# A change to a kernel

A Trainium2 kernel in Tile. Each change is traced through the code before it is run; then its result is given, and at the end why.

## The inputs

From the reference program:

~~~python
kernel_name = 'mk_flamingo_gated_d2_seqx_r2_d0c4ad'
~~~

The reference program's inputs, by name, type and shape:

~~~text
x: float32 [4, 1024, 1024]
ctx_2048: float32 [4, 1024, 1024]
g_xattn: float32 [2]
g_ffn: float32 [2]
L0_ffn_weight: float32 [1024, 1024]
L0_ffn_norm_weight: float32 [1024]
L1_ffn_router_w: float32 [1024, 8]
L1_ffn_Wa: float32 [8, 1024, 128]
L1_ffn_Wb: float32 [8, 128, 1024]
~~~

## The kernel

This version passes the check below. Parts that the changes do not touch are left out, as marked.

~~~python
import math
from contextlib import ExitStack
import concourse.bass as bass
import concourse.tile as tile
from concourse import bass_isa, mybir
from concourse.ap import dram_disjoint_views
from concourse.masks import make_identity, make_upper_triangular
from concourse._compat import with_exitstack
F32 = mybir.dt.float32
BF16 = mybir.dt.bfloat16
I32 = mybir.dt.int32
U32 = mybir.dt.uint32
AF = mybir.ActivationFunctionType
ALU = mybir.AluOpType
AX = mybir.AxisListType
RED = bass_isa.ReduceOp
PSUM = bass.MemoryType.PSUM
DRAM = bass.MemoryType.DRAM
P = 128
D = 1024
NB = D // P
HALF = 512
NE = 8
TOP_K = 2
NC = 2 * NE
ORDERED = {
    mybir.EngineType.PE, mybir.EngineType.DVE, mybir.EngineType.Activation, mybir.EngineType.Pool,
}
W_COL, K_COL, B_COL, XW = D, D + 2, D + 3, D + 4
LN_EPS = 1e-5
FP8_MAX = 448.0
ACT_EPS = 1e-4
W_EPS = 1e-6
RMS_EPS = 1e-6
SCALE_EPS = 1e-5
QP = 127.0
QN = -128.0
NORM_EPS = 1e-12
MAGIC = 1.5 * 2.0**23
# ... lines 40 to 56 left out
):
    nc = tc.nc
    B, S, _ = x.shape
    NT = B * S // P
    TPB = S // P
# ... lines 62 to 64 left out
    const = ctx.enter_context(tc.tile_pool(name="const", bufs=1))
    small = ctx.enter_context(tc.tile_pool(name="small", bufs=3))
    dram = ctx.enter_context(tc.tile_pool(name="dram", bufs=1, space=DRAM))
    ident = const.tile([P, P], F32, name="ident")
    make_identity(nc, ident)
    ident16 = const.tile([P, P], BF16, name="ident16")
    make_identity(nc, ident16)
    neg_half = const.tile([P, 1], F32, name="neg_half")
    nc.gpsimd.memset(neg_half, -0.5)
    half_c = const.tile([P, 1], F32, name="half_c")
    nc.gpsimd.memset(half_c, 0.5)
    neg_magic = const.tile([P, 1], F32, name="neg_magic")
    nc.gpsimd.memset(neg_magic, -MAGIC)
    gates = const.tile([P, 4], F32, name="gates")
    nc.sync.dma_start(gates[:, 0:2], g_xattn.partition_broadcast(P))
    nc.sync.dma_start(gates[:, 2:4], g_ffn.partition_broadcast(P))
    tg = const.tile([P, 4], F32, name="tg")
    nc.scalar.activation(tg, gates, AF.Tanh)
    tg_x0, tg_x1, tg_f0, tg_f1 = (tg[:, i : i + 1] for i in range(4))
    wb_sb = const.tile([P, NE, D], F32, name="wb_sb")
    gamma_sb = wb_sb[:, NE // 2, :]
    nc.sync.dma_start(gamma_sb, gamma.partition_broadcast(P))
    mean_all = const.tile([P, NT], F32, name="mean_all")
    a_all = const.tile([P, NT], F32, name="a_all")
    amax_all = const.tile([P, NT], F32, name="amax_all")
# ... lines 90 to 92 left out
    w_scale = const.tile([P, 1], F32, name="w_scale")
    NTOK = NT * P
    LIST = NTOK // P
    NROW = NC * LIST
    NS = (NTOK + (NE - 1) * (P - 1)) // P
    NU = 2 * NS
    LATE = 3
    EARLY = 12
    assert EARLY <= ((NT - LATE) * P - (NE - 1) * (P - 1)) // P
    x3_dram = dram.tile([NTOK + 1, XW], F32, name="x3")
    x4_dram = dram.tile([NTOK + 1, D], F32, name="x4")
    APART = 8
    list_dram = dram.tile([NROW + 1, P * APART], I32, name="lists")
    x1_dram = [dram.tile([P, D], F32, name=f"x1_{t}", tag=f"x1_{t}") for t in range(NT)]
    def power(dst, src, exponent):
        nc.gpsimd.tensor_tensor(dst, src, exponent, ALU.pow)
    def mean_var(src, name):
        st = small.tile([P, 2, 6], F32, tag="st", name=f"st_{name}")
        for j in range(2):
            nc.vector.bn_stats(st[:, j, :], src[:, j * HALF : (j + 1) * HALF])
        mv = small.tile([P, 2], F32, tag="mv", name=f"mv_{name}")
        nc.vector.bn_aggr(mv, st.rearrange("p a b -> p (a b)"))
        return mv
    def rsqrt_var(mv, name):
        ve = small.tile([P, 1], F32, tag="ve", name=f"ve_{name}")
        nc.vector.tensor_scalar(ve, mv[:, 1:2], LN_EPS, None, ALU.add)
        rstd = small.tile([P, 1], F32, tag="rstd", name=f"rstd_{name}")
        power(rstd, ve, neg_half)
        return rstd
    def normalize(dst, src, mv, rstd, name, scale=1.0):
        if scale != 1.0:
            k = small.tile([P, 1], F32, tag="lnk", name=f"lnk_{name}")
            nc.vector.tensor_scalar(k, rstd, scale, None, ALU.mult)
        else:
            k = rstd
        nb = small.tile([P, 1], F32, tag="lnb", name=f"lnb_{name}")
        nc.vector.tensor_scalar(nb, mv[:, 0:1], k, -1.0, ALU.mult, ALU.mult)
        nc.scalar.activation(dst, src, AF.Identity, bias=nb, scale=k)
    def cols(k):
        return slice(k * P, (k + 1) * P)
    with ExitStack() as s1:
        w1 = s1.enter_context(tc.tile_pool(name="w1", bufs=2))
        wqp = s1.enter_context(tc.tile_pool(name="wqp", bufs=4))
        ps_t = s1.enter_context(tc.tile_pool(name="ps_t", bufs=2, space=PSUM))
        ps_m = s1.enter_context(tc.tile_pool(name="ps_m", bufs=3, space=PSUM))
# ... lines 138 to 140 left out
        NH = HALF // P
        SPLIT = 5
        def junk():
            return wb_sb[:, 7, :]
        def total(src, name, mean=None, func=AF.Copy):
            tot = small.tile([P, 1], F32, tag=f"tot{func == AF.Copy}", name=f"tot_{name}")
            if mean is None:
                nc.scalar.activation(junk(), src, func, accum_out=tot)
            else:
                nc.scalar.activation(junk(), src, func, bias=mean, scale=-1.0, accum_out=tot)
            return tot
        class Fp8:
            def scales(self, amax, eps):
                name = self.name
                safe = small.tile([P, NB], F32, tag=f"safe{name[0]}", name=f"safe_{name}")
                nc.vector.tensor_scalar(safe, amax, eps, None, ALU.max)
                self.up = small.tile([P, NB], F32, tag=f"up{name[0]}", name=f"up_{name}")
                nc.vector.reciprocal(self.up, safe)
                nc.vector.tensor_scalar(self.up, self.up, FP8_MAX, None, ALU.mult)
                self.lift = small.tile([P, NB], F32, tag=f"lift{name[0]}", name=f"lift_{name}")
                nc.vector.tensor_scalar(self.lift, self.up, FP8_LIFT, None, ALU.mult)
                self.down = small.tile([P, NB], F32, tag=f"down{name[0]}", name=f"down_{name}")
                nc.vector.tensor_scalar(self.down, safe, 1.0 / FP8_MAX, None, ALU.mult)
            def round(self, src, size):
                name = self.name
                k16 = w1.tile([P, D], BF16, tag="k16", name=f"k16_{name}")
# ... lines 167 to 171 left out
                y = w1.tile([P, D], F32, tag="y", name=f"y8_{name}")
# ... lines 173 to 177 left out
                self.q = w1.tile([P, D], BF16, tag=f"q{name[0]}", name=f"q8_{name}")
                nc.vector.tensor_tensor(self.q, y, k16, ALU.subtract)
            def dequantize(self, dst, blocks):
                for k in blocks:
                    nc.scalar.activation(
                        dst[:, k, :], self.q[:, cols(k)], AF.Copy,
                        scale=self.down[:, k : k + 1],
                    )
        class Media(Fp8):
            def __init__(self, t):
                self.t, self.name = t, f"w{t}"
            def load(self):
                self.c = w1.tile([P, D], F32, tag="c", name=f"c_{self.t}", bufs=3)
                nc.sync.dma_start(self.c, vr[self.t])
            def range(self):
                rmax = small.tile([P, NB], F32, tag="rmaxw", name=f"rmax_{self.name}")
                nc.vector.tensor_reduce(
                    rmax, self.c.rearrange("p (b k) -> p b k", k=P), AX.X, ALU.max,
                    apply_absolute_value=True,
                )
                self.amax = small.tile([P, NB], F32, tag="bmax", name=f"bmax_{self.name}")
                nc.gpsimd.partition_all_reduce(self.amax, rmax, P, RED.max)
            def magnitude(self):
                self.size = w1.tile([P, D], BF16, tag="sizew", name=f"size_{self.name}")
                nc.scalar.activation(self.size, self.c, AF.Abs)
            def quantize(self):
                self.scales(self.amax, W_EPS)
                self.round(self.c, self.size)
                b, hf, j = self.t // TPB, self.t % TPB // NH, self.t % NH
                if j == 0:
                    wqs[b, hf] = wqp.tile([P, NB, HALF], F32, tag="wq", name=f"wq_{b}_{hf}")
                self.dst = wqs[b, hf][:, :, cols(j)]
                for k in range(SPLIT, NB):
                    nc.vector.tensor_scalar(
                        self.dst[:, k, :], self.q[:, cols(k)], self.down[:, k : k + 1], None,
                        ALU.mult,
                    )
            def store(self):
                self.dequantize(self.dst, range(SPLIT))
        class Rows(Fp8):
            def __init__(self, t):
                self.t, self.name = t, f"x{t}"
            def load(self):
                self.x = w1.tile([P, D], F32, tag="x", name=f"x_{self.t}", bufs=6)
                nc.sync.dma_start(self.x, xr[self.t])
            def sum(self):
                self.tot = total(self.x, f"a{self.t}")
            def mean(self):
                self.mu = small.tile([P, 1], F32, tag="mua", name=f"mu_a{self.t}")
                nc.vector.tensor_scalar(self.mu, self.tot, 1.0 / D, None, ALU.mult)
            def square(self):
                self.tot2 = total(self.x, f"b{self.t}", self.mu, AF.Square)
            def variance(self):
                ve = small.tile([P, 1], F32, tag="vea", name=f"ve_a{self.t}")
                nc.vector.tensor_scalar(ve, self.tot2, 1.0 / D, LN_EPS, ALU.mult, ALU.add)
                self.rstd = small.tile([P, 1], F32, tag="rstda", name=f"rstd_a{self.t}")
                power(self.rstd, ve, neg_half)
            def normalize(self):
                t = self.t
                nb = small.tile([P, 1], F32, tag="nba", name=f"nb_a{t}")
                nc.vector.tensor_scalar(nb, self.mu, self.rstd, -1.0, ALU.mult, ALU.mult)
                self.h = w1.tile([P, D], F32, tag="h", name=f"h_{t}")
                nc.scalar.activation(self.h, self.x, AF.Identity, bias=nb, scale=self.rstd)
                self.size = w1.tile([P, D], BF16, tag="sizex", name=f"size_{self.name}")
                nc.scalar.activation(self.size, self.x, AF.Abs, bias=nb, scale=self.rstd)
            def range(self):
                self.amax = small.tile([P, NB], F32, tag="amaxx", name=f"amax_{self.name}")
                nc.vector.tensor_reduce(
                    self.amax, self.h.rearrange("p (b k) -> p b k", k=P), AX.X, ALU.max,
                    apply_absolute_value=True,
                )
            def quantize(self):
                self.scales(self.amax, ACT_EPS)
                self.round(self.h, self.size)
            def restore(self):
                self.hd = w1.tile([P, NB, P], F32, tag="hd", name=f"hd_{self.t}")
                self.dequantize(self.hd, range(NB))
            def transpose(self):
                self.pt = []
                for g in range(2):
                    pt = ps_t.tile([P, 4, P], F32, tag="pt", name=f"ptx_{self.t}_{g}")
                    for j in range(4):
                        nc.tensor.transpose(pt[:, j, :], self.hd[:, 4 * g + j, :], ident)
                    self.pt.append(pt)
            def take(self):
                self.hT = w1.tile([P, NB, P], F32, tag="hT", name=f"hT_{self.t}")
                for g in range(2):
                    nc.scalar.copy(self.hT[:, 4 * g : 4 * g + 4, :], self.pt[g])
            def product(self, hf):
                if hf == 0:
                    self.pm = ps_m.tile([P, D], F32, tag="mm", name=f"mm_{self.t}")
                wq = wqs[self.t // TPB, hf]
                for k in range(NB):
                    nc.tensor.matmul(
                        self.pm[:, hf * HALF : (hf + 1) * HALF], self.hT[:, k, :], wq[:, k, :],
                        start=(k == 0), stop=(k == NB - 1),
                    )
            def residual(self):
                t = self.t
                self.x1 = w1.tile([P, D], F32, tag="x1", name=f"x1s_{t}")
                tot = small.tile([P, 1], F32, tag="totr", name=f"tot_r{t}")
                nc.vector.scalar_tensor_tensor(
                    self.x1, self.pm, tg_x0, self.x, ALU.mult, ALU.add, accum_out=tot
                )
                nc.sync.dma_start(x1_dram[t], self.x1)
                self.mean1 = mean_all[:, t : t + 1]
                nc.vector.tensor_scalar(self.mean1, tot, 1.0 / D, None, ALU.mult)
            def spread(self):
                self.tot3 = total(self.x1, f"c{self.t}", self.mean1, AF.Square)
                self.far = w1.tile([P, D], F32, tag="far", name=f"far_{self.t}", bufs=1)
                nc.scalar.activation(
                    self.far, self.x1, AF.Abs, bias=self.mean1, scale=-1.0
                )
            def factor(self):
                t = self.t
                va = small.tile([P, 1], F32, tag="va", name=f"va_{t}")
                nc.vector.tensor_scalar(
                    va, self.tot3, (1.0 + RMS_EPS) / D, RMS_EPS * LN_EPS, ALU.mult, ALU.add
                )
                power(a_all[:, t : t + 1], va, neg_half)
            def extreme(self):
                t = self.t
                um = small.tile([P, 1], F32, tag="um", name=f"um_{t}")
                u = wb_sb[:, 5, :]
                nc.vector.tensor_tensor_reduce(
                    u, self.far, gamma_abs, 1.0, 0.0, ALU.mult, ALU.max, um
                )
                nc.vector.tensor_tensor(
                    amax_all[:, t : t + 1], um, a_all[:, t : t + 1], ALU.mult
                )
        raw = []
        part = small.tile([P, NB], F32, tag="wpart", name="wpart", bufs=1)
        w_inv = small.tile([P, 1], F32, tag="winv", name="w_inv", bufs=1)
        def load_linear(hf):
            w = wqp.tile([P, NH, D], F32, tag="wq", name=f"w0_{hf}")
            nc.sync.dma_start(
                w, w_t[hf * HALF : (hf + 1) * HALF, :].rearrange("(j p) o -> p j o", p=P)
            )
            raw.extend(w[:, j, :] for j in range(NH))
        def ternary_sum(j):
            nc.scalar.activation(junk(), raw[j], AF.Abs, accum_out=part[:, j : j + 1])
        def ternary_scale():
            tot = small.tile([P, 1], F32, tag="wtot", name="wtot", bufs=1)
            nc.vector.tensor_reduce(tot, part, AX.X, ALU.add)
            tot_all = small.tile([P, 1], F32, tag="wtota", name="wtota", bufs=1)
            nc.gpsimd.partition_all_reduce(tot_all, tot, P, RED.add)
            nc.vector.tensor_scalar(
                w_scale, tot_all, 1.0 / (D * D), SCALE_EPS, ALU.mult, ALU.max
            )
            nc.vector.reciprocal(w_inv, w_scale)
        def ternary_block(j):
            w = raw[j]
            nc.vector.tensor_scalar(w, w, w_inv, 1.0, ALU.mult, ALU.min)
            nc.vector.tensor_scalar(w, w, -1.0, MAGIC, ALU.max, ALU.add)
            nc.scalar.activation(w0T[:, j, :], w, AF.Identity, bias=neg_magic)
        rows = [Rows(t) for t in range(NT)]
        media_t = [Media(t) for t in range(NT)]
        def at(items, t):
            return items[t] if 0 <= t < len(items) else None
        def step(t):
            near, new, ahead, past = (at(rows, t + i) for i in (1, 2, 3, -1))
            m, mp, mn = (at(media_t, t + TPB + i) for i in (0, -1, 2))
            rows[t].product(0)
            if past:
                past.residual()
            if near:
                near.restore()
            if m:
                m.range()
            if mp and t:
                mp.store()
            if m:
                m.magnitude()
            if new:
                new.range()
            if ahead:
                ahead.sum()
            if past:
                past.spread()
            if new:
                new.quantize()
            if near:
                near.transpose()
                near.take()
            rows[t].product(1)
            if ahead:
                ahead.mean()
                ahead.square()
            if past:
                past.factor()
            if m:
                m.quantize()
            if ahead:
                ahead.variance()
            if past:
                past.extreme()
            if ahead:
                ahead.normalize()
            if at(rows, t + 4):
                rows[t + 4].load()
            if mn:
                mn.load()
            last = t - (NT - TPB)
            if last in (0, 1):
                load_linear(last)
            if 1 <= last < 5:
                ternary_sum(2 * last - 2)
                ternary_sum(2 * last - 1)
            if last == 5:
                ternary_scale()
            if 5 <= last:
                for j in range(3 * (last - 5), min(3 * (last - 4), NB)):
                    ternary_block(j)
        def stats(r):
            r.sum()
            r.mean()
            r.square()
            r.variance()
            r.normalize()
        with tc.manual_schedule(engines=ORDERED):
            rows[0].load()
# ... lines 399 to 413 left out
            for t in range(1, TPB):
# ... lines 415 to 421 left out
                if t == 2:
                    stats(rows[1])
                elif t == 3:
                    rows[2].load()
                    rows[3].load()
                elif t == 5:
                    rows[1].range()
                    rows[1].quantize()
# ... lines 430 to 436 left out
    rowmax = small.tile([P, 1], F32, tag="rowmax", name="rowmax", bufs=1)
    nc.vector.tensor_reduce(rowmax, amax_all, AX.X, ALU.max)
    a_scale = const.tile([P, 1], F32, name="a_scale")
    nc.gpsimd.partition_all_reduce(a_scale, rowmax, P, RED.max)
    nc.vector.tensor_scalar(a_scale, a_scale, SCALE_EPS, None, ALU.max)
    to_q = const.tile([P, 1], F32, name="to_q")
    nc.vector.reciprocal(to_q, a_scale)
    nc.vector.tensor_scalar(to_q, to_q, QP, None, ALU.mult)
    aq_all = const.tile([P, NT], F32, name="aq_all")
    nc.vector.tensor_scalar(aq_all, a_all, to_q, None, ALU.mult)
    f0_scale = const.tile([P, 1], F32, name="f0_scale")
    nc.vector.tensor_scalar(f0_scale, a_scale, 1.0 / QP, w_scale, ALU.mult, ALU.mult)
    nc.vector.tensor_tensor(f0_scale, f0_scale, tg_f0, ALU.mult)
    before = const.tile([P, P], BF16, name="before")
    make_upper_triangular(nc, before, float(APART), diag=False)
    steps16 = const.tile([P, P], BF16, name="steps16")
    nc.gpsimd.memset(steps16, float(APART))
    unit_i = const.tile([P, NU], I32, name="unit_i")
    nc.gpsimd.iota(unit_i, pattern=[[1, NU]], base=0, channel_multiplier=0)
    unit_f = const.tile([P, NU], F32, name="unit_f")
    nc.vector.tensor_copy(unit_f, unit_i)
    class_f = unit_f[:, 0:NC]
    token = const.tile([P, NT], I32, name="token")
    nc.gpsimd.iota(token, pattern=[[P, NT]], base=0, channel_multiplier=1)
    seen = const.tile([P, NC], BF16, name="seen")
    nc.gpsimd.memset(seen, 0.0)
    wts = ctx.enter_context(tc.tile_pool(name="wts", bufs=1))
    wa_sb = wts.tile([P, NE, NB, P], F32, name="wa_sb")
    wr_sb = wts.tile([P, NB, NE], F32, name="wr_sb")
    eT_x = wts.tile([P, 2 * 4, XW], F32, name="eT_x")
# ... lines 467 to 472 left out
    w2 = ctx.enter_context(tc.tile_pool(name="w2", bufs=2))
    ps_s = ctx.enter_context(tc.tile_pool(name="ps_s", bufs=2, space=PSUM))
    ps_t = ctx.enter_context(tc.tile_pool(name="ps_t2", bufs=1, space=PSUM))
    ps_v = ctx.enter_context(tc.tile_pool(name="ps_v", bufs=2, space=PSUM))
    ps_a = ctx.enter_context(tc.tile_pool(name="ps_a", bufs=1, space=PSUM))
    nowhere = w2.tile([P, P * APART], I32, tag="kv", name="nowhere")
# ... lines 479 to 482 left out
    zero = w2.tile([P, XW], F32, tag="x", name="zero", bufs=6)
# ... lines 484 to 488 left out
    def late(t):
        return int(t >= NT - LATE)
    xs, kvs, qs, vTs = {}, {}, {}, {}
    def load_rows(t):
        xs[t] = w2.tile([P, XW], F32, tag="x", name=f"y_{t}", bufs=6)
        nc.sync.dma_start(xs[t][:, 0:D], x1_dram[t])
    def load_keys(t):
        kvs[t] = w2.tile([P, D], F32, tag="kv", name=f"kv_{t}")
        nc.sync.dma_start(kvs[t], mr[t])
    def load_values(t):
        vTs[t] = w2.tile([P, NB, P], F32, tag="vT", name=f"vT_{t}")
        nc.sync.dma_start(vTs[t].rearrange("p k j -> p (k j)"), vr[t])
    def load_router():
        nc.sync.dma_start(wr_sb, w_router.rearrange("(k p) e -> p k e", p=P))
    def load_expert(e):
        nc.sync.dma_start(wa_sb[:, e, :, :], wa[e].rearrange("(k p) r -> p k r", p=P))
    def halves(hf):
        return slice(hf * HALF, (hf + 1) * HALF)
    class BitLinear:
        def __init__(self, t):
            self.t, self.x = t, xs[t][:, 0:D]
        def scale(self):
            t = self.t
            self.u = wb_sb[:, 5, :]
            nc.vector.scalar_tensor_tensor(
                self.u, self.x, mean_all[:, t : t + 1], gamma_sb, ALU.subtract, ALU.mult
            )
        def clip(self):
            t = self.t
            nc.vector.tensor_scalar(
                self.u, self.u, aq_all[:, t : t + 1], QP, ALU.mult, ALU.min
            )
        def quantize(self):
            nc.vector.tensor_scalar(self.u, self.u, QN, MAGIC, ALU.max, ALU.add)
            self.q = q16
            nc.scalar.activation(self.q, self.u, AF.Identity, bias=neg_magic)
        def transpose(self):
            self.pt = ps_t.tile([P, NB, P], BF16, tag="pt", name=f"ptq_{self.t}")
            for k in range(NB):
                nc.tensor.transpose(self.pt[:, k, :], self.q[:, k * P : (k + 1) * P], ident16)
            self.qT = qT16.rearrange("p (k j) -> p k j", k=NB)
            nc.scalar.copy(self.qT, self.pt)
        def product(self, hf):
            cols = halves(hf)
            po = ps_a.tile([P, HALF], F32, tag="acc", name=f"f0_{self.t}_{hf}")
            for k in range(NB):
                nc.tensor.matmul(
                    po, self.qT[:, k, :], w0T[:, k, cols],
                    start=(k == 0), stop=(k == NB - 1),
                )
            self.po = po
        def add(self, hf):
            cols = halves(hf)
            nc.vector.scalar_tensor_tensor(
                self.x[:, cols], self.po, f0_scale, self.x[:, cols], ALU.mult, ALU.add
            )
        def moments(self):
            self.mv = mean_var(self.x, f"c{self.t}")
            self.rstd = rsqrt_var(self.mv, f"c{self.t}")
        def offset(self):
            t = self.t
            self.k = small.tile([P, 1], F32, tag="lnk", name=f"lnk_c{t}")
            nc.vector.tensor_scalar(self.k, self.rstd, 1.0 / math.sqrt(P), None, ALU.mult)
            self.nb = small.tile([P, 1], F32, tag="lnb", name=f"lnb_c{t}")
            nc.vector.tensor_scalar(self.nb, self.mv[:, 0:1], self.k, -1.0, ALU.mult, ALU.mult)
        def queries(self):
            t = self.t
            qs[t] = w2.tile([P, D], F32, tag="q", name=f"q_{t}")
            nc.scalar.activation(qs[t], self.x, AF.Identity, bias=self.nb, scale=self.k)
    class Softmax:
        def __init__(self, t, mb):
            self.t, self.mb, self.name = t, mb, f"{t}_{mb}"
        def scores(self):
            t, mb, kv = self.t, self.mb, kvs[self.t]
            sc = ps_s.tile([P, D], F32, tag="sc", name=f"sc_{self.name}")
# ... lines 564 to 568 left out
            nmax = small.tile([P, 1], F32, tag="nmax", name=f"nmax_{self.name}")
            nc.vector.tensor_reduce(nmax, sc, AX.X, ALU.max, negate=True)
            self.rden = small.tile([P, 1], F32, tag="rden", name=f"rden_{self.name}")
            self.e = w2.tile([P, D], F32, tag="e", name=f"e_{self.name}", bufs=3)
            self.den = small.tile([P, 1], F32, tag="den", name=f"den_{self.name}")
            nc.scalar.activation(self.e, sc, AF.Exp, bias=nmax, accum_out=self.den)
        def total(self):
            nc.vector.reciprocal(self.rden, self.den)
        def weights(self):
            nc.scalar.activation(self.e, self.e, AF.Copy, scale=self.rden)
        def turn(self):
            t, hf, j = self.t, self.mb // 4, self.mb % 4
            if j == 0:
                sq = w2.tile([P, 4, XW], F32, tag="sq", name=f"sq_{t}_{hf}")
# ... lines 583 to 600 left out
        def cross(self):
            t, j = self.t, self.mb % 4
            if j == 0:
                eT = w2.tile([P, 4, XW], F32, tag="sq", name=f"eT_{t}")
# ... lines 605 to 608 left out
            pts = [
                pool.tile([P, 4, P], F32, tag=tag, name=f"pt_e_{self.name}_{tag}")
                for pool, tag in ((ps_t, "pt"), (ps_a, "acc"))
            ]
            for g, pt in enumerate(pts):
                for i in range(4):
                    k = 4 * g + i
                    nc.tensor.transpose(pt[:, i, :], self.e[:, k * P : (k + 1) * P], ident)
            nc.scalar.copy(eT[:, 0:4, j, :], pts[0])
            nc.vector.tensor_copy(eT[:, 4:8, j, :], pts[1])
    def crossed(t, mb):
        return t == NT - 1 and mb >= 4
    sqs, eTs, avs = {}, {}, {}
    def attend(t, hf, piece):
        if piece == 0:
            avs[t] = ps_v.tile([P, HALF], F32, tag="av", name=f"av_{t}_{hf}")
# ... lines 625 to 634 left out
    def attended(t, hf):
        cols, x = halves(hf), xs[t]
        nc.vector.scalar_tensor_tensor(
            x[:, cols], avs[t], tg_x1, x[:, cols], ALU.mult, ALU.add
        )
    class Route:
        def __init__(self, t):
            self.t, self.x = t, xs[t]
        def moments(self):
            t = self.t
            self.mv = mean_var(self.x, f"d{t}")
            ve = small.tile([P, 1], F32, tag="ve", name=f"ve_d{t}")
# ... lines 647 to 649 left out
            self.nrm = small.tile([P, 1], F32, tag="nrm", name=f"nrm_{t}")
# ... lines 651 to 657 left out
        def normalize(self):
            t = self.t
            nb = self.x[:, B_COL : B_COL + 1]
            nc.vector.tensor_scalar(nb, self.mv[:, 0:1], self.rstd, -1.0, ALU.mult, ALU.mult)
            self.h = w2.tile([P, D], F32, tag="h", name=f"hm_{t}", bufs=1)
            nc.scalar.activation(
                self.h, self.x[:, 0:D], AF.Identity, bias=nb, scale=self.rstd
            )
        def transpose(self, g):
            if g == 0:
                self.hT = w2.tile([P, NB, P], F32, tag="mT", name=f"hmT_{self.t}", bufs=1)
            self.pt = ps_t.tile([P, 4, P], F32, tag="pt", name=f"pt_hmT_{self.t}_{g}")
            for j in range(4):
                k = 4 * g + j
                nc.tensor.transpose(
                    self.pt[:, j, :], self.h[:, k * P : (k + 1) * P], ident
                )
        def take(self, g):
            nc.scalar.copy(self.hT[:, 4 * g : 4 * g + 4, :], self.pt)
        def logits(self):
            self.pr = ps_a.tile([P, NE], F32, tag="acc", name=f"pr_{self.t}")
            for k in range(NB):
                nc.tensor.matmul(
                    self.pr, self.hT[:, k, :], wr_sb[:, k, :],
                    start=(k == 0), stop=(k == NB - 1),
                )
        def softmax(self):
            t = self.t
            nc.vector.reciprocal(self.nrm, self.nrm)
            lg = small.tile([P, NE], F32, tag="lg", name=f"lg_{t}")
            nc.vector.tensor_scalar(lg, self.pr, self.nrm, None, ALU.mult)
            lmax = small.tile([P, 1], F32, tag="lmax", name=f"lmax_{t}")
            nc.vector.tensor_reduce(lmax, lg, AX.X, ALU.max, negate=True)
            self.pe = small.tile([P, NE], F32, tag="pe", name=f"pe_{t}")
            self.den = small.tile([P, 1], F32, tag="rsum", name=f"rsum_{t}")
            nc.scalar.activation(self.pe, lg, AF.Exp, bias=lmax, accum_out=self.den)
        def choose(self):
# ... lines 695 to 697 left out
            top = small.tile([P, 8], F32, tag="top", name=f"top_{t}")
            nc.vector.max(top, pe)
            idx = small.tile([P, 8], U32, tag="idx", name=f"idx_{t}")
            nc.vector.max_index(idx, top, pe)
            idf = small.tile([P, TOP_K], F32, tag="idf", name=f"idf_{t}")
            nc.vector.tensor_copy(idf, idx[:, 0:TOP_K])
            wsum = small.tile([P, 1], F32, tag="wsum", name=f"wsum_{t}")
            nc.vector.tensor_tensor(wsum, top[:, 0:1], top[:, 1:2], ALU.add)
            nc.vector.reciprocal(wsum, wsum)
            rw = small.tile([P, 3], F32, tag="rw", name=f"rw_{t}")
# ... lines 708 to 710 left out
            rise = small.tile([P, 2], F32, tag="rise", name=f"rise_{t}")
            nc.gpsimd.tensor_scalar(rise[:, 0:1], i0, i1, None, ALU.is_lt)
            nc.gpsimd.tensor_scalar(rise[:, 1:2], i0, i1, None, ALU.is_gt)
            kept = small.tile([P, 2], F32, tag="kept", name=f"kept_{t}")
            nc.gpsimd.tensor_scalar(kept, rw[:, 0:2], rise[:, 0:1], None, ALU.mult)
            moved = small.tile([P, 2], F32, tag="moved", name=f"moved_{t}")
            nc.gpsimd.tensor_scalar(moved, rw[:, 1:3], rise[:, 1:2], None, ALU.mult)
            nc.gpsimd.tensor_tensor(self.x[:, W_COL : W_COL + 2], kept, moved, ALU.add)
            nc.sync.dma_start(x3_parts[late(t)][t * P : (t + 1) * P, :], self.x)
            self.cls = small.tile([P, TOP_K], F32, tag="cls", name=f"cls_{t}")
            low = self.cls[:, 0:1]
            nc.gpsimd.tensor_scalar(low, i0, i1, None, ALU.min)
            nc.gpsimd.tensor_scalar(self.cls[:, 1:2], i0, i1, float(NE), ALU.max, ALU.add)
        def classify(self):
            self.oh = small.tile([P, NC], BF16, tag="oh", name=f"oh_{self.t}")
            for i in range(TOP_K):
                part = slice(i * NE, (i + 1) * NE)
                nc.vector.tensor_scalar(
                    self.oh[:, part], class_f[:, part], self.cls[:, i : i + 1], None,
                    ALU.is_equal,
                )
        def count(self):
            self.pk = ps_t.tile([P, NC], F32, tag="pt", name=f"pk_{self.t}")
            nc.tensor.matmul(self.pk, steps16, seen, start=True, stop=False)
            nc.tensor.matmul(self.pk, before, self.oh, start=False, stop=True)
        def enlist(self):
            t = self.t
            ahead = small.tile([P, NC], F32, tag="ahead", name=f"ahead_{t}")
            nc.vector.tensor_tensor(ahead, self.pk, self.oh, ALU.mult)
            nc.vector.tensor_tensor(seen, seen, self.oh, ALU.add)
            rank = small.tile([P, TOP_K], F32, tag="rank", name=f"rank_{t}")
            nc.vector.tensor_reduce(
                rank, ahead.rearrange("p (i e) -> p i e", i=TOP_K), AX.X, ALU.add
            )
            self.slot = small.tile([P, TOP_K], I32, tag="slot", name=f"slot_{t}")
            nc.vector.scalar_tensor_tensor(
                self.slot, self.cls, float(NTOK * APART), rank, ALU.mult, ALU.add
            )
        def send(self):
            t = self.t
            for i in range(TOP_K):
                nc.gpsimd.indirect_dma_start(
                    lists[2 * late(t) + i].rearrange("r c -> (r c)").unsqueeze(1),
                    bass.IndirectOffsetOnAxis(ap=self.slot[:, i : i + 1], axis=0),
                    token[:, t : t + 1],
                    None,
                )
    def step(t, mb, before):
        now = Softmax(t, mb) if 0 <= t < NT else None
        lin, lin2 = lins.get(t + 1), lins.get(t + 2)
        done = t - 1 if 0 < t <= NT else None
        route, listed = routes.get(t - 2), routes.get(t - 3)
        if route and mb == 3:
            route.transpose(0)
            route.take(0)
        if now:
            now.scores()
        if before and not crossed(before.t, before.mb):
            before.turn()
        if now:
            now.total()
            now.weights()
        if mb == 0:
            if listed:
                listed.count()
            if route:
                attended(t - 2, 1)
                route.moments()
        elif mb == 1:
            if lin:
                lin.add(0)
            if route:
                route.normalize()
            if listed:
                listed.enlist()
        elif mb == 2:
            if listed:
                listed.send()
            if lin2:
                lin2.scale()
        elif mb == 3:
            if lin:
                lin.add(1)
            if lin2:
                lin2.clip()
        elif mb == 4:
            if done is not None:
                attended(done, 0)
            if lin2:
                lin2.quantize()
        elif mb == 5:
            if lin:
                lin.moments()
            if route:
                route.softmax()
        elif mb == 6:
            if lin:
                lin.offset()
                lin.queries()
            if route:
                route.choose()
        elif mb == 7:
            if route:
                route.classify()
        if done is not None:
            attend(done, mb // 4, mb % 4)
            if mb == 7:
                routes[done] = Route(done)
        if mb == 2 and lin:
            lin.product(1)
        elif mb == 3 and route:
            route.transpose(1)
            route.take(1)
        elif mb == 4 and route:
            route.logits()
        elif mb == 5 and lin2:
            lin2.transpose()
        elif mb == 7 and lin2:
            lin2.product(0)
        if before and crossed(before.t, before.mb):
            before.cross()
        if mb == 0 and 0 <= t < NT:
            load_values(t)
        if mb == 2 and t + 3 < NT:
            load_rows(t + 3)
            lins[t + 3] = BitLinear(t + 3)
        if mb == 3 and 0 <= t + 1 < NT:
            load_keys(t + 1)
        if mb == 4 and t == 0:
            load_router()
        elif mb == 4 and 0 < t <= NE:
            load_expert(t - 1)
        return now
    plans = ctx.enter_context(tc.tile_pool(name="plans", bufs=1))
    upto = plans.tile([NC, NC], BF16, name="upto")
    make_upper_triangular(nc, upto, 1.0, diag=True)
    nc.gpsimd.memset(upto[0:NE, NE:NC], 0.0)
    row_i = plans.tile([P, 1], I32, name="row_i")
    nc.gpsimd.iota(row_i, pattern=[[1, 1]], base=0, channel_multiplier=1)
    row_f = plans.tile([P, 1], F32, name="row_f")
    nc.vector.tensor_copy(row_f, row_i)
    kind = plans.tile([NC, 1], F32, name="kind")
    nc.vector.tensor_scalar(kind, row_f[0:NC, :], float(NE), None, ALU.is_ge)
    ecol = plans.tile([NC, 1], F32, name="ecol")
    nc.vector.scalar_tensor_tensor(
        ecol, kind, -float(NE), row_f[0:NC, :], ALU.mult, ALU.add
    )
    expert = plans.tile([NC, P], F32, name="expert")
    nc.gpsimd.memset(expert, 0.0)
    nc.vector.tensor_scalar(expert, expert, ecol, None, ALU.add)
    class Plan:
        def __init__(self, name, n, classes, earlier=None):
            self.name, self.n, self.nc, self.earlier = name, n, classes, earlier
            self.idx = self.tile("idx", P, n, I32)
            self.experts = self.tile("experts", 1, n, I32)
        def tile(self, name, rows, cols=1, dtype=F32):
            tag = f"{name}_{self.name}" if name in ("idx", "experts", "taken") else name
            return plans.tile([rows, cols], dtype, tag=tag, name=f"{name}_{self.name}")
        def measure(self):
            n, e = self.nc, self.earlier
            count = ps_a.tile([n, 1], F32, tag="acc", name=f"count_{self.name}")
            nc.tensor.matmul(count, seen[:, 0:n], steps16[:, 0:1], start=True, stop=True)
            half = (P - 1) / (2.0 * P)
            u = self.tile("units", n)
            nc.vector.tensor_scalar(u, count, 1.0 / (P * APART), half if e else -half, ALU.mult, ALU.add)
            nc.vector.tensor_scalar(u, u, MAGIC, MAGIC, ALU.add, ALU.subtract)
            if e:
                nc.vector.tensor_tensor(u[0 : e.nc, :], u[0 : e.nc, :], e.taken, ALU.subtract)
            self.units = u
            self.units16 = self.tile("units16", n, dtype=BF16)
            nc.vector.tensor_copy(self.units16, u)
        def place(self):
            n, e = self.nc, self.earlier
            ends_ps = ps_a.tile([n, 1], F32, tag="acc", name=f"ends_ps_{self.name}")
            nc.tensor.matmul(ends_ps, upto[0:n, 0:n], self.units16, start=True, stop=True)
            ends, starts = self.tile("ends", n), self.tile("starts", n)
            nc.vector.scalar_tensor_tensor(
                ends, kind[0:n, :], float(NS - EARLY), ends_ps, ALU.mult, ALU.add
            )
            nc.vector.tensor_tensor(starts, ends, self.units, ALU.subtract)
            self.vals = self.tile("vals", n, 2)
            nc.vector.memset(self.vals[:, 1:2], 1.0)
            nc.vector.tensor_scalar(
                self.vals[:, 0:1], row_f[0:n, :], float(LIST), starts, ALU.mult, ALU.subtract
            )
            if e:
                nc.vector.tensor_tensor(
                    self.vals[0 : e.nc, 0:1], self.vals[0 : e.nc, 0:1], e.taken, ALU.add
                )
            self.of = self.tile("of", n, self.n)
            nc.vector.tensor_scalar(self.of, unit_f[0:n, 0 : self.n], starts, None, ALU.is_ge)
            nc.vector.scalar_tensor_tensor(
                self.of, unit_f[0:n, 0 : self.n], ends, self.of, ALU.is_lt, ALU.mult
            )
            if not e:
                first = self.tile("first", n)
                nc.vector.tensor_scalar(first, starts, float(self.n), None, ALU.min)
                self.taken = self.tile("taken", n)
                nc.vector.tensor_scalar(
                    self.taken, ends, float(self.n), first, ALU.min, ALU.subtract
                )
        def find(self):
            n, m = self.nc, self.n
            er = ps_a.tile([P, m], F32, tag="acc", name=f"er_{self.name}")
            nc.tensor.matmul(er, expert[0:n, :], self.of, start=True, stop=True)
            nc.vector.tensor_copy(self.experts, er[0:1, :])
            got = ps_a.tile([m, 2], F32, tag="acc", name=f"got_{self.name}")
            nc.tensor.matmul(got, self.of, self.vals, start=True, stop=True)
            rest, base = self.tile("rest", m), self.tile("base", m)
            nc.vector.tensor_scalar(rest, row_f[0:m, :], float(NROW), None, ALU.subtract)
            nc.vector.tensor_copy(base, got[:, 0:1])
            rows_f = self.tile("rows_f", m)
            nc.vector.scalar_tensor_tensor(rows_f, got[:, 1:2], rest, base, ALU.mult, ALU.add)
            rows = self.tile("rows", m, dtype=I32)
            nc.vector.tensor_scalar(rows, rows_f, float(NROW), None, ALU.add)
            self.lists = w2.tile([P, P * APART], I32, tag="h", name=f"lists_{self.name}", bufs=1)
            src = list_dram if self.earlier else lists[0]
            nc.gpsimd.indirect_dma_start(
                self.lists[0:m, :], None, src[:, :], bass.IndirectOffsetOnAxis(ap=rows[:, :1], axis=0)
            )
        def list(self):
            m = self.n
            lists_f = w2.tile([P, P], F32, tag="mT", name=f"lists_f_{self.name}", bufs=1)
            lists_f = lists_f[0:m, :]
            nc.vector.tensor_copy(
                lists_f, self.lists[0:m, :].rearrange("m (r a) -> m r a", a=APART)[:, :, 0]
            )
            pl = ps_t.tile([P, m], F32, tag="pt", name=f"pl_{self.name}")
            nc.tensor.transpose(pl, lists_f, ident[0:m, 0:m])
            nc.vector.tensor_copy(self.idx, pl)
    early = Plan("early", EARLY, NE)
    rest = Plan("rest", NU - EARLY, NC, early)
    out_rows = out.rearrange("b s d -> (b s) d")
    sums = dram_disjoint_views(x4_dram, NS) + dram_disjoint_views(out_rows, NS)
    arena = {}
    class Unit:
        def __init__(self, s):
            self.s, self.i = s, s // NS
            self.held = NS <= s < NS + 2
            self.plan, self.j = (early, s) if s < EARLY else (rest, s - EARLY)
        def spots(self):
            return bass.IndirectOffsetOnAxis(ap=self.plan.idx[:, self.j : self.j + 1], axis=0)
        def gather(self):
            s, j = self.s, self.j % 16
            if self.plan is early:
                place = eT_x[:, s + 1, :] if 3 <= s < 7 else None
            elif j < 10:
                place = arena["x"][:, j - 4, :] if j in (4, 5) else eT_x[:, j - j // 6 * 2, :]
            else:
                place = None
            if place is None:
                place = w2.tile([P, XW], F32, tag="x", name=f"xg_{s}", bufs=6)
            self.x, self.to = place, place[:, 0:D]
            src = x3_parts[0][0 : (NT - LATE) * P] if self.plan is early else x3_dram
            nc.gpsimd.indirect_dma_start(
                place, None, src[:, :], self.spots(), bounds_check=NTOK - 1, oob_is_err=False
            )
        def resume(self):
            if self.i:
                j = self.s % 4
                if j < 2:
                    self.to = w2.tile([P, D], F32, tag="vT", name=f"to_{self.s}")
                else:
                    self.to = arena["x"][:, j, 0:D]
                nc.gpsimd.indirect_dma_start(
                    self.to, None, x4_dram[:, :], self.spots(),
                    bounds_check=NTOK - 1, oob_is_err=False,
                )
        def normalize(self):
            self.h = w2.tile([P, D], F32, tag="kv", name=f"hg_{self.s}")
            nc.scalar.activation(
                self.h, self.x[:, 0:D], AF.Identity,
                bias=self.x[:, B_COL : B_COL + 1], scale=self.x[:, K_COL : K_COL + 1],
            )
        def transpose(self):
            s = self.s
            self.hT = w2.tile([P, NB, P], F32, tag="q", name=f"hgT_{s}")
            if self.plan is early:
                pt = ps_s.tile([P, NB, P], F32, tag="sc", name=f"pt_hg_{s}")
                pts = [pt[:, 0:4, :], pt[:, 4:8, :]]
            else:
                pts = [
                    pool.tile([P, 4, P], F32, tag=tag, name=f"pt_hg_{s}_{tag}")
                    for pool, tag in ((ps_t, "pt"), (ps_a, "acc"))
                ]
            for k in range(NB):
                nc.tensor.transpose(
                    pts[k // 4][:, k % 4, :], self.h[:, k * P : (k + 1) * P], ident
                )
            for g, pt in enumerate(pts):
                nc.scalar.copy(self.hT[:, 4 * g : 4 * g + 4, :], pt)
        def choose(self):
            j = self.j
            self.e = nc.vector.value_load(
                self.plan.experts[0:1, j : j + 1], min_val=0, max_val=NE - 1
            )
            self.wa = arena["w"][:, self.s % 2, 0:D].rearrange("p (k r) -> p k r", k=NB)
            nc.vector.tensor_copy(
                arena["w"][:, self.s % 2, 0:D],
                wa_sb[:, bass.ds(self.e, 1), :, :].rearrange("p o k r -> p (o k r)"),
            )
            self.wb = arena["w"][:, 2 + self.s % 2, 0:D]
        def fetch(self):
            nc.vector.tensor_copy(
                self.wb, wb_sb[:, bass.ds(self.e, 1), :].rearrange("p o d -> p (o d)")
            )
        def down(self):
            s = self.s
            po = ps_v.tile([P, P], F32, tag="av", name=f"dn_{s}")
            for k in range(NB):
                nc.tensor.matmul(
                    po, self.wa[:, k, :], self.hT[:, k, :],
                    start=(k == 0), stop=(k == NB - 1),
                )
            self.yT = w2.tile([P, P], F32, tag="yT", name=f"ygT_{s}")
            nc.scalar.copy(self.yT, po)
        def up(self):
            po = ps_s.tile([P, D], F32, tag="sc", name=f"up_{self.s}")
            for hf in range(2):
                nc.tensor.matmul(
                    po[:, halves(hf)], self.yT, self.wb[:, halves(hf)], start=True, stop=True
                )
            self.po = po
        def finish(self):
            s, i = self.s, self.i
            weight = self.x[:, W_COL + i : W_COL + i + 1]
            if self.held:
                tag = ("h", "mT")[s - NS]
                self.o = w2.tile([P, D], F32, tag=tag, name=f"og_{s}", bufs=1)
                nc.vector.tensor_scalar(self.o, self.po, weight, None, ALU.mult)
                return
            self.o = w2.tile([P, D], F32, tag="e", name=f"og_{s}", bufs=3)
            nc.vector.scalar_tensor_tensor(
                self.o, self.po, weight, self.to, ALU.mult, ALU.add
            )
            self.send()
        def settle(self):
            nc.vector.tensor_tensor(self.o, self.o, self.to, ALU.add)
            self.send()
        def send(self):
            nc.gpsimd.indirect_dma_start(
                sums[self.s], self.spots(), self.o, None,
                bounds_check=NTOK - 1, oob_is_err=False,
            )
    us = [Unit(s) for s in range(NU)]
    def nothing():
        pass
    def tail(before):
        t = NT - 1
        listed, last = routes[t - 2], routes[t - 1]
        before.cross()
        for name in ("w", "x"):
            arena[name] = w2.tile([P, 4, XW], F32, tag="sq", name=f"arena_{name}")
        nc.gpsimd.memset(arena["x"][:, 3, D - 12 : XW], 0.0)
        for i in (3, 7):
            nc.gpsimd.memset(eT_x[:, i, D - 12 : XW], 0.0)
        attended(t - 1, 1)
        last.moments()
        for u in us[3:6]:
            u.gather()
        attend(t, 0, 0)
        listed.count()
        attend(t, 0, 1)
        last.normalize()
        listed.enlist()
        listed.send()
        attend(t, 0, 2)
        last.transpose(0)
        last.take(0)
        attend(t, 0, 3)
        last.transpose(1)
        last.take(1)
        attended(t, 0)
        attend(t, 1, 0)
        last.logits()
        us[0].normalize()
        attend(t, 1, 1)
        last.softmax()
        us[1].normalize()
        last.choose()
        last.classify()
        us[6].gather()
        attend(t, 1, 2)
        attend(t, 1, 3)
        us[0].choose()
        us[1].choose()
        us[0].fetch()
        attended(t, 1)
        routes[t] = Route(t)
        routes[t].moments()
        us[0].transpose()
        last.count()
        last.enlist()
        last.send()
        us[1].transpose()
        us[0].down()
        routes[t].normalize()
        us[2].normalize()
    def hooks(s):
        h = [nothing] * 4
        r = routes[NT - 1]
        if s == 0:
            h[3] = lambda: (r.transpose(0), r.take(0))
        elif s == 1:
            h[1] = lambda: (r.transpose(1), r.take(1))
            h[3] = r.logits
        elif s == 2:
            h[0] = r.softmax
            h[1] = r.choose
            h[3] = r.classify
        elif s == 3:
            h[1] = lambda: (r.count(), r.enlist(), r.send())
            h[2] = rest.measure
        elif s == 4:
            h[1] = rest.place
            h[3] = rest.find
        elif s == 6:
            h[1] = rest.list
        return h
    lins, now, routes = {}, None, {}
    load_rows(0)
    lins[0] = BitLinear(0)
    with tc.manual_schedule(engines=ORDERED):
        for t in range(-2, NT):
            for mb in range(NB):
                if t == NT - 1 and mb == 4:
                    early.find()
                now = step(t, mb, now)
                e = (t - NT + 2) * NB + mb - 3
                if 0 <= e < NE:
                    nc.sync.dma_start(wb_sb[:, e, :], wb[e])
                if t == NT - 1:
                    if mb == 2:
                        early.measure()
                    elif mb == 3:
                        early.place()
                    elif mb == 6:
                        early.list()
                        for u in us[0:3]:
                            u.gather()
        tail(now)
        done = 7
        for s, u in enumerate(us):
            begin, first, second, end = hooks(s)
            begin()
            ahead = min(s + 7, EARLY) if s < 7 else min(s + 14, done + 2)
            for a in us[done:ahead]:
                a.gather()
            done = max(done, min(ahead, NU))
            if s == NS:
                u.resume()
                us[s + 1].resume()
            if s + 1 < NU:
                us[s + 1].down()
            first()
            if s + 2 < NU:
                us[s + 2].choose()
                us[s + 2].transpose()
            second()
            if s + 3 < NU:
                us[s + 3].normalize()
            if s + 1 < NU:
                us[s + 1].fetch()
            u.up()
            if s == NS + 2:
                us[NS].settle()
                us[NS + 1].settle()
            u.finish()
            if NS <= s < NU - 2:
                us[s + 2].resume()
            end()
_INS = [
    "x", "ctx_2048", "ctx_2048_t", "g_xattn", "g_ffn", "L0_ffn_weight_t", "L0_ffn_norm_weight",
    "L1_ffn_router_w", "L1_ffn_Wa", "L1_ffn_Wb",
]
_OUTS = [((4, 1024, 1024), "float32")]
def kernel(**inputs):
    import numpy as _np
    import concourse.bacc as _bacc
    import concourse.tile as _tile
    from concourse import mybir as _mybir
    from concourse.bass_utils import run_bass_kernel_spmd as _run
    inputs = dict(inputs)
    m = _np.asarray(inputs["ctx_2048"]).reshape(-1, P, NB, P)
    inputs["L0_ffn_weight_t"] = _np.asarray(inputs["L0_ffn_weight"]).T
    inputs["ctx_2048_t"] = m.transpose(0, 3, 2, 1).reshape(-1, D)
    nc = _bacc.Bacc("TRN2", target_bir_lowering=False, num_devices=1)
    arrays, args = {}, []
    for name in _INS:
        a = _np.ascontiguousarray(inputs[name])
        arrays[f"in_{name}_dram"] = a
        args.append(
            nc.dram_tensor(
                f"in_{name}_dram", a.shape, _mybir.dt.from_np(a.dtype), kind="ExternalInput"
            ).ap()
        )
    for i, (shape, dtype) in enumerate(_OUTS):
        dt = _mybir.dt.from_np(_np.dtype(dtype))
        args.append(nc.dram_tensor(f"out_{i}_dram", shape, dt, kind="ExternalOutput").ap())
    with _tile.TileContext(nc) as tc:
        flamingo_kernel(tc, *args)
    r = _run(nc, [arrays], core_ids=[0])
    return r.results[0]["out_0_dram"]
~~~

## The check

Each version is built for the chip and then run in the instruction-level simulator with its race detector on. The run must end, and the outputs must be finite and agree with the reference within bounds. A version can fail by a data race, a semaphore race, a deadlock, NaN or inf, wrong values, a read of memory that it has not written, or a refusal by the build. The simulator fills memory that was never written with NaN and refuses most reads of bytes that still belong to an earlier tile. Tile gives a tile its slot at its first write; tiles of one tag take their slots in the order in which the code first writes them, while other ready work may be reordered; a deadlock over slots is found when the kernel is built.

## Change 1, to the kernel above

~~~diff
--- before.py
+++ after.py
@@ -914,7 +914,7 @@
             er = ps_a.tile([P, m], F32, tag="acc", name=f"er_{self.name}")
             nc.tensor.matmul(er, expert[0:n, :], self.of, start=True, stop=True)
             nc.vector.tensor_copy(self.experts, er[0:1, :])
-            got = ps_a.tile([m, 2], F32, tag="acc", name=f"got_{self.name}")
+            got = ps_t.tile([m, 2], F32, tag="pt", name=f"got_{self.name}")
             nc.tensor.matmul(got, self.of, self.vals, start=True, stop=True)
             rest, base = self.tile("rest", m), self.tile("base", m)
             nc.vector.tensor_scalar(rest, row_f[0:m, :], float(NROW), None, ALU.subtract)
@@ -1104,8 +1104,8 @@
         last.send()
         us[1].transpose()
         us[0].down()
+        us[2].normalize()
         routes[t].normalize()
-        us[2].normalize()
     def hooks(s):
         h = [nothing] * 4
         r = routes[NT - 1]
@@ -1133,8 +1133,6 @@
     with tc.manual_schedule(engines=ORDERED):
         for t in range(-2, NT):
             for mb in range(NB):
-                if t == NT - 1 and mb == 4:
-                    early.find()
                 now = step(t, mb, now)
                 e = (t - NT + 2) * NB + mb - 3
                 if 0 <= e < NE:
@@ -1144,7 +1142,9 @@
                         early.measure()
                     elif mb == 3:
                         early.place()
-                    elif mb == 6:
+                    elif mb == 5:
+                        early.find()
+                    elif mb == 7:
                         early.list()
                         for u in us[0:3]:
                             u.gather()
~~~

### Trace

1. The hunks.
   - Hunk 1: `got` in `Plan.find` moves from `ps_a` tag "acc" to `ps_t` tag "pt" (both bufs=1), for `early` (m=12) and `rest`.
   - Hunk 2: at the end of `tail`, `us[2].normalize()` (tag "kv") comes before `routes[t].normalize()` (tag "h").
   - Hunk 3: `early.find()` no longer runs before `step(NT-1, 4)`.
   - Hunk 4: `early.find()` runs after step mb=5. `early.list()` and the gathers of units 0..2 move from after mb=6 to after mb=7.

2. Sizes. The output is 4×1024 rows, so NTOK=4096, NT=32, NS=(4096+889)//128=38, NU=76 and `rest.n`=64. `got` is [12,2] or [64,2] fp32, 8 bytes per partition. The "pt" slot already holds [P,4,P] F32, which is 2048 B or one bank. No PSUM growth follows. The matmul writes PSUM from partition 0 with `start=True`, and VectorE reads it, which is legal.

3. Could "pt" be held when `early.find` runs at t=31 after mb=5? `listed.count` (mb 0) is read by `listed.enlist` (mb 1). `route.transpose(0)` and `(1)` at mb 3 are each followed by `take`. `lin2` is `lins.get(33)`, which is None. At the end of step mb=5, `before` is (31,4), so `before.cross()` fills "pt" and "acc", then empties both with `nc.scalar.copy(... pts[0])` and `nc.vector.tensor_copy(... pts[1])`. Both readers are issued before `find`, so PE waits only on earlier instructions. No slot cycle appears.

4. Could "acc" be held? `route.logits()` at mb 4 writes `pr`, and `route.softmax()` at mb 5 reads it through `lg`, before the cross and before `er`. Had `find` fallen between logits and softmax there would be a cycle; it comes after both. `er` is then read by the copy into `self.experts`. The next "acc" user is the cross at mb 6, after that copy.

5. Two banks in `find`: PE may write `got` in the "pt" bank while VectorE reads `er` in the "acc" bank. The Trainium skill's PSUM page puts collisions at bank × quadrant, and these are different banks. The two readers of `got` are the `base` copy and the `rows_f` operation. The latter takes `got[:, 1:2]` as its only PSUM tensor input, since `rest` and `base` are SBUF. The next "pt" writer, cross(31,5) in step 6, gets the slot after both.

6. Tag "h" (bufs=1): `hm_29` is written at mb 1 and last read by `route.transpose(1)` at mb 3. `lists_early` is written after mb 5 and read in `list` after mb 7. The next owner is `hm_30`, in `last.normalize()` in `tail`. The order holds. Tag "mT": `hmT_29` is last read by logits at mb 4, `lists_f` comes after mb 7, and `hmT_30` comes in `tail`. That is free too.

7. Does the later `find` read changed data? `listed` at t=31 is route 28, not late (28 < 29), and it sends at mb 2. The next `listed.send` is route 29 in `tail`, a late one. `seen` is next changed in `tail`, while `measure` still runs after mb 2. `ends`, `starts`, `vals`, `of` and `units` have bufs=1 but are rewritten only by `rest.measure` at s=3. The early values survive.

8. Gathers after mb 7: tag "x" has 6 slots. Live are `xs[29]`, `xs[30]` and `xs[31]`, leaving three for units 0..2. `x3_parts[0]` rows of tile 28 were sent at step 30, mb 6. `idx` is written by `list` before the gathers. First readers: `us[0].normalize()` is well inside `tail`, and `us[3:6]` gather after `list`. `experts` is written in `find`, before `us[0].choose()`.

9. PE and "pt" in `list`: step 7 ends with cross(31,6), emptied; `pl` is then written and copied to `idx`. `tail` starts with `before.cross()`, which for the "pt" slot waits for that copy only.

10. `rest.find` at the end of s=4: `r.count` and `r.enlist` at s=3 open and close "pt"; `r.logits` (s=1) and `r.softmax` (s=2) close "acc"; `rest.place` (s=4) reads `ends_ps` before. Units 6 and below transpose through `ps_s`, since plan early covers s<12. Both slots are free, and `rest.list` at s=6 is the next "pt" user.

11. The swap in `tail`: "kv" has 2 slots, holding the h of units 0 and 1. `us[2].normalize` needs unit 0's slot, whose readers in `us[0].transpose()` are issued earlier. It reads only `us[2].x`, gathered already. `routes[31].normalize` writes "h" after `last.transpose(1)`. Its `nb` comes from VectorE, which waits on nothing from `us[2].normalize`. ACT therefore meets no cycle; values are unchanged.

12. Bodies of `turn`, `attend` and part of `cross` and `scores` are left out; nothing rests on them here.

13. No fault is found. The riskiest new access is `got` in the single "pt" bank just after cross(31,4); `nc.scalar.copy(eT[:, 0:4, j, :], pts[0])` closes it. The forecast is a pass.

Verdict before the run: it passes the check (chance of passing: 90 in 100).

### Result

The version passed the check. It also gave the right result on a Trainium2 chip.

## Why change 1 passed

A near version deadlocked:

~~~text
DeadlockException: Deadlock detected!
Tile er_early_14185 (needed by I-14186, InstMatmult from kernel.py::915) is waiting for a slot of tag 'acc' of pool 'ps_a' (bufs=1); all of that tag's slots are held by pr_29_14176.
If the tiles on a line above must be live at the same time, raise bufs= for their tag or give some of them another tag.
  line 1210, in kernel: with _tile.TileContext(nc) as tc:
~~~

From that version to this one:

~~~diff
--- before.py
+++ after.py
@@ -1143,5 +1143,5 @@
                     elif mb == 3:
                         early.place()
-                    elif mb == 4:
+                    elif mb == 5:
                         early.find()
                     elif mb == 7:
~~~

The place most easily broken is the single "acc" slot of `ps_a` in the last row of steps (t=31). `route.logits()` at mb 4 allocates `pr_29`. Its only printed reader is `nc.vector.tensor_scalar(lg, self.pr, self.nrm, None, ALU.mult)` in `softmax`, issued at mb 5. `early.find()` opens with `er`, which needs that same slot.

In the near version `elif mb == 4: early.find()` places the `er` matmul after logits but before softmax. The message names exactly this: `er_early_14185` waits for tag 'acc' (bufs=1), held by `pr_29_14176`. The order written under `tc.manual_schedule(engines=ORDERED)` likely keeps the releasing read behind `find`: VectorE's copy of `er` precedes softmax, and that copy needs the blocked matmul.

With `elif mb == 5:` the softmax read is already issued. `before.cross()` then takes and empties both "acc" and "pt" with its two copies, so `er` and the moved `got` each wait only on earlier instructions. The rule comes from the message and the code: on a bufs=1 tag, the last reader of the old tile must not be held, by data or by the written engine order, behind the first write of the next.

The trace in hindsight. The forecast was right. Step 4 decided it: it placed `find` after both logits and softmax and said that falling between them "would be a cycle", which the near run confirms.

Step 7 is false where it says "`ends`, `starts`, `vals`, `of` and `units` have bufs=1 but are rewritten only by `rest.measure` at s=3". `measure` rewrites `units`; the other four are rewritten by `rest.place` at s=4. Both come after the early reads, so its conclusion stands.

Step 8 counts `xs[29]` as live after mb 7, but its last printed reader is the `nc.sync.dma_start` of `self.x` in `choose`, issued at mb 6. The miscount is on the safe side: the three gathers have slots either way.

The recount gives 38, 76 and 64 as written. The passing run settles the moved `got`, the later `list` and gathers, and the swapped normalizes. Step 12 overstates when it says that nothing rests on the left-out bodies: the account of who holds "pt" and "acc" assumes that those lines keep neither slot across `find`. The passing run is consistent with that.

To carry over. When a block that allocates from a bufs=1 PSUM tag is moved among manually ordered steps, find the tile holding that slot at the new position and check that its last reader is already issued there, since producer and reader may sit in neighbouring steps.
